# A change to a kernel

A Trainium2 kernel in raw Bass for eight cores. Each change is traced through the code before it is run; then its result is given, and at the end why.

## The inputs

From the reference program:

~~~python
kernel_name = 'mk_seq_postln_d1_jaxref_4096_555321'
def setup_inputs(seed: int = 0):
    np.random.seed(seed)
    _w = jnp.asarray
    def _L0_attn_setup():
        import jax, jax.numpy as jnp
        import numpy as np
        BLOCK_H = 32
        BLOCK_W = 32
        N_FEAT = 4096
        K_FEAT = 4096
        key = jax.random.key(seed)
        k1, k2, k3 = jax.random.split(key, 3)
        data = jax.random.normal(k1, (4, 1024, K_FEAT), dtype=jnp.float32)
        weight = jax.random.normal(k2, (N_FEAT, K_FEAT), dtype=jnp.float32) * 0.02
        nb, kb = (N_FEAT // BLOCK_H, K_FEAT // BLOCK_W)
        block_pattern = jax.random.randint(k3, (nb, kb), 0, 2, dtype=jnp.int32)
        mask = jnp.repeat(jnp.repeat(block_pattern, BLOCK_H, axis=0), BLOCK_W, axis=1)
        return {'data': data, 'weight': weight, 'mask': mask}
    _L0_attn_in = _L0_attn_setup()
    def _L0_ffn_setup():
        import jax, jax.numpy as jnp
        import numpy as np
        OUT, IN = (4096, 4096)
        PACKED = (OUT * IN + 1) // 2
        def _dequant_weight(weight_packed, scale, zero_point):
            low = (weight_packed & 15).astype(jnp.float32)
            high = (weight_packed >> 4 & 15).astype(jnp.float32)
            unpacked = jnp.stack([low, high], axis=1).reshape(-1)
            w = unpacked[:OUT * IN].reshape(OUT, IN)
            return (w - zero_point) * scale
        key = jax.random.key(seed)
        k1, k2, k3, k4, k5 = jax.random.split(key, 5)
        x = jax.random.normal(k1, (4, 2048, IN), dtype=jnp.float32)
        weight_packed = jax.random.randint(k2, (PACKED,), 0, 256, dtype=jnp.int32)
        scale = jax.random.uniform(k3, (OUT, 1), dtype=jnp.float32) * 0.01 + 0.0001
        zero_point = jax.random.uniform(k4, (OUT, 1), dtype=jnp.float32) * 8.0
        bias = jax.random.normal(k5, (OUT,), dtype=jnp.float32) * 0.02
        return {'x': x, 'weight_packed': weight_packed, 'scale': scale, 'zero_point': zero_point, 'bias': bias}
    _L0_ffn_in = _L0_ffn_setup()
    _d = {
        "L0_attn_data": _L0_attn_in["data"],
        "L0_attn_weight": _L0_attn_in["weight"],
        "L0_attn_mask": _L0_attn_in["mask"],
        "L0_ffn_weight_packed": _L0_ffn_in["weight_packed"],
        "L0_ffn_scale": _L0_ffn_in["scale"],
        "L0_ffn_zero_point": _L0_ffn_in["zero_point"],
        "L0_ffn_bias": _L0_ffn_in["bias"],
    }
    _x0 = _d["L0_attn_data"]
    _d["L0_attn_data"] = jax.random.normal(jax.random.fold_in(jax.random.key(seed), 1), (2, 4096, 4096), dtype=_x0.dtype)
    del _x0
    return _d
~~~

## The kernel

This version passes the check below. Parts that the changes do not touch are left out, as marked.

~~~python
import numpy as np
from contextlib import ExitStack
import concourse.bass as bass
import concourse.mybir as mybir
from concourse.bass_utils import run_bass_kernel_spmd
F32 = mybir.dt.float32
BF16 = mybir.dt.bfloat16
I32 = mybir.dt.int32
AF = mybir.ActivationFunctionType
ALU = mybir.AluOpType
AX = mybir.AxisListType
N_CORES = 8
KAPPA = 0.5 ** 0.5
def build_program(D, SC):
    assert D == 4096 and SC == 1024
    C = 32
    HW = 512
    NV0 = 1
    NCG = 8
    NCH = 8
    nc = bass.Bass("TRN2", target_bir_lowering=False,
                   dynamic_dma_scratch_size=1024)
    t_xk = nc.dram_tensor("xk", [NCG, 128, 4 * SC], F32, kind="ExternalInput")
    t_w0 = nc.dram_tensor("w0", [NCG, 128, 512 * NV0], F32, kind="ExternalInput")
    t_w1 = nc.dram_tensor("w1", [C - NV0, 2, 128, 2048], F32, kind="ExternalInput")
    t_mk = nc.dram_tensor("mk", [C, 2, 128, 2048], I32, kind="ExternalInput")
    t_pk = nc.dram_tensor("pk", [NCH, 8, 64, 2048], I32, kind="ExternalInput")
    t_szb = nc.dram_tensor("szb", [NCH, 3 * HW], F32, kind="ExternalInput")
    t_sh = nc.dram_tensor("sh", [128, 1], I32, kind="ExternalInput")
    t_out = nc.dram_tensor("out", [SC, D], F32, kind="ExternalOutput")
    with ExitStack() as st_:
        E = st_.enter_context
        xbuf = E(nc.sbuf_tensor("xbuf", [128, 2 * C * HW], BF16))
        hbuf = E(nc.sbuf_tensor("hbuf", [128, 2 * C * HW], BF16))
        ring = E(nc.sbuf_tensor("ring", [128, 20480], F32))
        acc = E(nc.sbuf_tensor("acc", [128, 3072], F32))
        ones = E(nc.sbuf_tensor("ones", [128, 128], F32))
        invd = E(nc.sbuf_tensor("invd", [128, 1], F32))
        one1 = E(nc.sbuf_tensor("one1", [128, 1], F32))
        epsk = E(nc.sbuf_tensor("epsk", [128, 1], F32))
        bmr = E(nc.sbuf_tensor("bmr", [128, 2 * 2 * C], F32))
        bm = E(nc.sbuf_tensor("bm", [128, 4 * C], F32))
        shs = E(nc.sbuf_tensor("shs", [128, 1], I32))
        epsc = E(nc.sbuf_tensor("epsc", [128, 1], F32))
        mv1 = E(nc.sbuf_tensor("mv1", [128, 16], F32))
        nv1 = E(nc.sbuf_tensor("nv1", [128, 8], F32))
        rr1 = E(nc.sbuf_tensor("rr1", [128, 8], F32))
        esum = E(nc.sbuf_tensor("esum", [128, 8], F32))
        st2 = E(nc.sbuf_tensor("st2", [128, 128], F32))
        red2 = E(nc.sbuf_tensor("red2", [128, 16], F32))
        mv2 = E(nc.sbuf_tensor("mv2", [128, 16], F32))
        nv2 = E(nc.sbuf_tensor("nv2", [128, 8], F32))
        rr2 = E(nc.sbuf_tensor("rr2", [128, 8], F32))
        nm2 = E(nc.sbuf_tensor("nm2", [128, 8], F32))
# ... lines 55 to 60 left out
        ps = [E(nc.psum_tensor("ps%d" % i, [128, HW], F32)) for i in range(8)]
        RB_WM, RB_WR, RB_MR = 0, 32768, 57344
        def f32_at(byte, n):
            return ring[:, byte // 4: byte // 4 + n]
        def i32_at(byte, n):
            return ring_i[:, byte // 4: byte // 4 + n]
        def bf_at(byte, n):
            return ring_bf[:, byte // 2: byte // 2 + n]
        def wm_w(v, c):
            o = 4096 * (v % 4) + 128 * c
            return ring_bf[:, o: o + 128]
        def xt(h, c):
            o = C * HW * h + HW * c
            return xbuf[:, o: o + HW]
        def ht(h, v):
            o = C * HW * h + HW * v
            return hbuf[:, o: o + HW]
        def slab(v):
            return bf_at(RB_WR + 1024 * v, HW) if v < 24 else bf_at(1024 * (v - 24), HW)
        def slab4(k):
            return bf_at(RB_WR + 4096 * k, 4 * HW) if k < 6 else bf_at(4096 * (k - 6), 4 * HW)
        def hct(j, n):
            o = 2 * D * (j // 2) + 2 * HW * n + j % 2
            return bass.AP(xbuf, o, [[2 * C * HW, 128], [2, HW]])
        def x2_cols(j, c0, cn):
            o = 2 * D * (j // 2) + 2 * c0 + j % 2
            return bass.AP(xbuf, o, [[2 * C * HW, 128], [2, cn]])
        def h_tok(h, v, j):
            o = C * HW * h + HW * v + 256 * (j // 2) + j % 2
            return bass.AP(hbuf, o, [[2 * C * HW, 128], [2, 128]])
        def acc_tok(o, j):
            return bass.AP(acc, o + 256 * (j // 2) + j % 2, [[3072, 128], [2, 128]])
        def stg_at(k):
            return 24576 // 4 + 1024 * (k % 2)
        def tmp(t):
            return f32_at(8192 + 2048 * t, HW)
        def fout(j, half):
            b = 16384 if j % 2 == 0 else RB_MR
            return f32_at(b + 8192 * half, 2048)
        def bcrow(n, r):
            o = 1536 * (n % 2) + HW * r
            return acc[:, o: o + HW]
        def acc_s(h):
            return acc[:, HW * h: HW * (h + 1)]
        def acc_q(h):
            return acc[:, SC + HW * h: SC + HW * (h + 1)]
        def acc_e(h):
            o = 2 * D * h + 3584
            return x_f[:, o: o + HW]
        def acc_e_tok(h, j):
            o = 2 * D * h + 3584 + 256 * (j // 2) + j % 2
            return bass.AP(x_f, o, [[C * HW, 128], [2, 128]])
        def sqb(i):
            return acc[:, 2 * SC + HW * (i % 2): 2 * SC + HW * (i % 2 + 1)]
        def junk(t):
            return bf_at(8192 + 2048 * t, HW)
        def idx(v, h):
            if v < C - 4:
                return 2 * v + h
            return 2 * (C - 4) + 4 * h + (v - (C - 4))
        vh = sorted(((v, h) for v in range(C) for h in range(2)), key=lambda a: idx(*a))
        def bank1(v, h):
            return (2 * v + h) % 8
        BANK2 = (2, 4, 6, 1, 5, 7, 0, 3)
        def sem(name):
            return E(nc.semaphore(name))
# ... lines 127 to 131 left out
        q_bc = [sem("q_rows%d" % i) for i in range(2)]
        q_tr = [sem("q_token_order%d" % i) for i in range(2 * NCH)]
        q_out = [sem("q_out%d" % i) for i in range(4)]
        s_cst = sem("s_constants")
        s_az = sem("s_acc_zeroed")
# ... lines 137 to 150 left out
        s_ln = sem("s_logvar1")
        s_r = sem("s_rstd1")
        s_cen = sem("s_h_centered")
        s_ea = sem("s_acc_centered")
        s_em = sem("s_centered_cols")
        s_es = sem("s_centered_sum")
        s_zs = sem("s_zero_scaled")
        s_tp = sem("s_h_blocks_turned")
        s_un = sem("s_unpacked")
        s_cast = sem("s_slab_cast")
        s_slab = sem("s_slab_free")
        s_g2 = sem("s_gemm2")
        s_a, s_b, s_c, s_x2 = sem("s_epi_scale"), sem("s_epi_zero"), sem("s_epi_res"), sem("s_epi_x2")
        s_q2 = sem("s_squares2")
        s_red2, s_mv2, s_nv2 = sem("s_sums2"), sem("s_means2"), sem("s_negvar2")
        s_ln2, s_r2, s_nm2 = sem("s_logvar2"), sem("s_rstd2"), sem("s_shift2")
        s_fa, s_fv = sem("s_final_scalar"), sem("s_final_vector")
        blk = E(nc.Block())
        @blk.sync
        def _(e):
            def load_mask(i):
                if i >= 3:
                    e.wait_ge(s_red, i - 2)
                e.dma_start(out=i32_at(RB_MR + 8192 * (i % 3), 2048),
                            in_=t_mk.ap()[i // 2, i % 2]).then_inc(q_m[i % 3], 16)
            def load_x(g):
                if g >= 4:
                    e.wait_ge(s_xc, g - 3)
                e.dma_start(out=hst[:, 4096 * (g % 4): 4096 * (g % 4 + 1)],
                            in_=t_xk.ap()[g]).then_inc(q_x[g % 4], 16)
            def load_w0(g):
                if g >= 3:
                    e.wait_ge(s_wf, g - 2)
                e.dma_start(out=f32_at(RB_WR + 8192 * (g % 3), 512 * NV0),
                            in_=t_w0.ap()[g]).then_inc(q_w[g % 3], 16)
            def load_w(v, j):
                i = NCG + 2 * (v - NV0) + j
                e.wait_ge(s_wf, i - 2)
                e.dma_start(out=f32_at(RB_WR + 8192 * (i % 3), 2048),
                            in_=t_w1.ap()[v - NV0, j]).then_inc(q_w[i % 3], 16)
            def load_rows(n):
                if n < 2:
                    e.wait_ge(s_st, 2)
                    e.wait_ge(s_mb, 2)
                    e.wait_ge(s_aq, 2 * C)
                else:
                    e.wait_ge(s_x2, 8 * (n - 1))
                e.dma_start(out=acc[:, 1536 * (n % 2): 1536 * (n % 2 + 1)],
                            in_=bass.AP(t_szb, 1536 * n, [[0, 128], [1, 1536]])
                            ).then_inc(q_bc[n % 2], 16)
            def move_h(n, h):
                k = 2 * n + h
                e.wait_ge(s_tp, k + 1)
                if n >= 7:
                    e.wait_ge(s_em, h + 1)
                o = stg_at(k)
                for a in range(4):
                    for b in range(4):
                        e.dma_start(
                            out=x_i[32 * b: 32 * b + 32, 2 * D * h: 2 * D * (h + 1)].rearrange(
                                "p (u n a w) -> p u n a w", u=2, n=NCH, a=4)[:, :, n, a, :],
                            in_=ring_i[32 * a: 32 * a + 32, o: o + 1024].rearrange(
                                "p (u b w) -> p u b w", u=2, b=4)[:, :, b, :]
                            ).then_inc(q_tr[k], 16)
            e.dma_start(out=shs[:], in_=t_sh.ap()).then_inc(q_sh, 16)
            for i in range(2 * NV0):
# ... lines 217 to 228 left out
            move_h(0, 1)
            for n in range(1, NCH):
                move_h(n, 0)
                if n >= 2:
                    load_rows(n)
                move_h(n, 1)
            for j in range(8):
                for half in range(2):
                    if j < 7:
                        e.wait_ge(s_fa, 2 * j + half + 1)
                    elif half == 0:
                        e.wait_ge(s_fv, 1)
                    else:
                        e.wait_ge(s_fa, 15)
                    e.dma_start(out=bass.AP(t_out, D * (256 * (j // 2) + j % 2) + 2048 * half,
                                            [[2 * D, 128], [1, 2048]]),
                                in_=fout(j, half)).then_inc(q_out[2 * (j % 2) + half], 16)
            for i in range(4):
                e.wait_ge(q_out[i], 64)
        @blk.gpsimd
        def _(e):
            e.memset(acc[:, 0: 2 * SC], 0.0).then_inc(s_az, 1)
            e.wait_ge(s_az, 1)
            def add_stats(i):
                v, h = vh[i]
                e.wait_ge(s_ev, i + 1)
                if v > 0:
                    e.wait_ge(s_as, idx(v - 1, h) + 1)
                e.tensor_tensor(acc_s(h), acc_s(h), ht(h, v), ALU.add).then_inc(s_as, 1)
                e.wait_ge(s_sq, i + 1)
                if v > 0:
                    e.wait_ge(s_aq, idx(v - 1, h) + 1)
                e.tensor_tensor(acc_q(h), acc_q(h), sqb(i), ALU.add).then_inc(s_aq, 1)
            def add_centered(h, v):
                e.wait_ge(s_cen, C * h + v + 1)
                if v == 1:
                    e.wait_ge(s_g1, 60 + 4 * h)
                    e.tensor_tensor(acc_e(h), ht(h, 0), ht(h, 1), ALU.add).then_inc(s_ea, 1)
                else:
                    e.wait_ge(s_ea, (C - 1) * h + v - 1)
                    e.tensor_tensor(acc_e(h), acc_e(h), ht(h, v), ALU.add).then_inc(s_ea, 1)
            def scale_zero(n):
                e.wait_ge(q_bc[n % 2], 16 * (n // 2 + 1))
                e.tensor_tensor(bcrow(n, 1), bcrow(n, 1), bcrow(n, 0), ALU.mult).then_inc(s_zs, 1)
            for i in range(2 * C - 4):
                add_stats(i)
            cuts = (1, 6, 11, 12, C)
            for t in range(4):
                add_stats(2 * C - 4 + t)
                for v in range(cuts[t], cuts[t + 1]):
                    add_centered(0, v)
            scale_zero(0)
            for v in range(1, C):
                add_centered(1, v)
            for n in range(1, NCH):
                scale_zero(n)
        @blk.vector
        def _(e):
            def reduce_mask(i):
                e.wait_ge(q_m[i % 3], 16 * (i // 3 + 1))
                src = i32_at(RB_MR + 8192 * (i % 3), 2048).rearrange("p (b n) -> p b n", b=2)
                e.tensor_reduce(bmr[:, 2 * i: 2 * i + 2], src, AX.X, ALU.add).then_inc(s_red, 1)
                e.wait_ge(s_red, i + 1)
                e.tensor_scalar(bm[:, 2 * i: 2 * i + 2], bmr[:, 2 * i: 2 * i + 2],
                                0.0, None, ALU.is_gt).then_inc(s_bm, 1)
            def cast_x(g):
                e.wait_ge(q_x[g % 4], 16 * (g // 4 + 1))
                dst = bass.AP(xbuf, 4 * g * HW,
                              [[2 * C * HW, 128], [HW, 4], [C * HW, 2], [1, HW]])
                src = hst[:, 4096 * (g % 4): 4096 * (g % 4 + 1)].rearrange(
                    "p (c h s) -> p c h s", h=2, s=HW)
                e.tensor_copy(dst, src).then_inc(s_xc, 1)
            def regroup_x(h, q):
                e.wait_ge(s_xc, NCG)
                o = C * HW // 2 * h + 64 * q
                pat = [[C * HW, 128], [1, 64], [HW // 2, C]]
                e.transpose(bass.AP(h_i, o, pat), bass.AP(x_i, o, pat)).then_inc(s_rt, 1)
            def evict(i):
                v, h = vh[i]
                e.wait_ge(s_g1, i + 1)
                e.wait_ge(s_rt, 4 * h + 4)
                e.tensor_tensor(ht(h, v), ps[bank1(v, h)][:, 0:HW], ht(h, v),
                                ALU.add).then_inc(s_ev, 1)
            def unpack(n, k):
                i = 8 * n + k
                e.wait_ge(q_pk[i % 3], 16 * (i // 3 + 1))
                t = i32_at(RB_MR + 8192 * (i % 3), 2048)
                e.tensor_scalar(t, t, shs[:, 0:1], 15, ALU.logical_shift_right,
                                ALU.bitwise_and).then_inc(s_un, 1)
            def center(h, v):
                e.wait_ge(s_mb, h + 1)
                m = ps[3 * h][:, 0:HW]
                if v == 0:
                    e.wait_ge(s_as, 60 + 4 * h)
                    e.wait_ge(s_sq, 60 + 4 * h)
                e.scalar_tensor_tensor(ht(h, v), ht(h, v), KAPPA, m, ALU.mult,
                                       ALU.subtract).then_inc(s_cen, 1)
            def turn_h(n, h):
                k = 2 * n + h
                e.wait_ge(s_cen, C * h + 4 * n + 4)
                if k < 2:
                    e.wait_ge(s_g1, 2 * C)
                else:
                    e.wait_ge(q_tr[k - 2], 256)
                e.transpose(bass.AP(ring_i, stg_at(k), [[20480, 128], [32, 4], [128, 8], [1, 32]]),
                            bass.AP(h_i, C * HW // 2 * h + HW // 2 * 4 * n,
                                    [[C * HW, 128], [256, 4], [32, 8], [1, 32]])
                            ).then_inc(s_tp, 1)
            def stats1(h):
                b = ps[2] if h == 0 else ps[5]
                e.wait_ge(s_st, h + 1)
                e.tensor_copy(mv1[:, 8 * h: 8 * h + 8], b[:, 0:8]).then_inc(s_sc, 1)
                e.wait_ge(s_sc, 3 * h + 1)
                e.tensor_tensor(nv1[:, 4 * h: 4 * h + 4], mv1[:, 8 * h: 8 * h + 4],
                                mv1[:, 8 * h: 8 * h + 4], ALU.mult).then_inc(s_sc, 1)
                e.wait_ge(s_sc, 3 * h + 2)
                e.tensor_tensor(nv1[:, 4 * h: 4 * h + 4], nv1[:, 4 * h: 4 * h + 4],
                                mv1[:, 8 * h + 4: 8 * h + 8], ALU.subtract).then_inc(s_sc, 1)
            def centered_sum(h):
                e.wait_ge(s_em, h + 1)
                b = ps[BANK2[4 * h]]
                e.tensor_copy(esum[:, 4 * h: 4 * h + 4], b[:, 0:4]).then_inc(s_es, 1)
            def epi_a(n, j, t):
                i = 8 * n + j
                e.wait_ge(s_g2, i + 1)
                e.wait_ge(q_bc[n % 2], 16 * (n // 2 + 1))
                if i < 4:
                    e.wait_ge(s_cen, 2 * C)
                else:
                    e.wait_ge(s_x2, i - 3)
                    e.wait_ge(s_q2, i - 3)
                e.tensor_tensor(tmp(t), ps[BANK2[j]][:, 0:HW], bcrow(n, 0),
                                ALU.mult).then_inc(s_a, 1)
            def epi_b(n, j, t):
                e.wait_ge(s_a, 8 * n + j + 1)
                e.wait_ge(s_es, j // 4 + 1)
                e.wait_ge(s_zs, n + 1)
                e.scalar_tensor_tensor(tmp(t), bcrow(n, 1), esum[:, j: j + 1], tmp(t),
                                       ALU.mult, ALU.subtract, reverse1=True).then_inc(s_b, 1)
            def epi_c(n, j, t):
                e.wait_ge(s_b, 8 * n + j + 1)
                e.wait_ge(q_tr[2 * n + j // 4], 256)
                e.tensor_tensor(tmp(t), tmp(t), hct(j, n), ALU.add).then_inc(s_c, 1)
            def epi_x2(n, j, t):
                e.wait_ge(s_c, 8 * n + j + 1)
                e.wait_ge(s_r, j // 4 + 1)
                e.scalar_tensor_tensor(hct(j, n), tmp(t), rr1[:, j: j + 1], bcrow(n, 2),
                                       ALU.mult, ALU.add,
                                       accum_out=st2[:, 16 * j + n: 16 * j + n + 1]
                                       ).then_inc(s_x2, 1)
            def stats2(j):
                e.wait_ge(s_q2, 8 * 7 + j + 1)
                e.wait_ge(s_x2, 8 * 7 + j + 1)
                e.tensor_reduce(red2[:, 2 * j: 2 * j + 2],
                                st2[:, 16 * j: 16 * j + 16].rearrange("p (k n) -> p k n", k=2),
                                AX.X, ALU.add).then_inc(s_red2, 1)
                e.wait_ge(s_red2, j + 1)
                e.tensor_scalar(mv2[:, 2 * j: 2 * j + 2], red2[:, 2 * j: 2 * j + 2],
                                1.0 / D, None, ALU.mult).then_inc(s_mv2, 1)
                e.wait_ge(s_mv2, j + 1)
                e.scalar_tensor_tensor(nv2[:, j: j + 1], mv2[:, 2 * j: 2 * j + 1],
                                       mv2[:, 2 * j: 2 * j + 1], mv2[:, 2 * j + 1: 2 * j + 2],
                                       ALU.mult, ALU.subtract).then_inc(s_nv2, 1)
            def shift2(j):
                e.wait_ge(s_r2, j + 1)
                e.tensor_scalar(nm2[:, j: j + 1], mv2[:, 2 * j: 2 * j + 1], rr2[:, j: j + 1],
                                -1.0, ALU.mult, ALU.mult).then_inc(s_nm2, 1)
            e.memset(ones[:], KAPPA / D).then_inc(s_cst, 1)
            e.memset(invd[:], 1.0 / D).then_inc(s_cst, 1)
            e.memset(one1[:], 1.0).then_inc(s_cst, 1)
            e.memset(epsk[:], 1e-5 * KAPPA * KAPPA).then_inc(s_cst, 1)
            e.memset(epsc[:], 1e-5).then_inc(s_cst, 1)
            for i in range(2 * NV0):
# ... lines 402 to 449 left out
            for v in range(9):
                center(0, v)
            evict(61)
            unpack(0, 6)
            unpack(0, 7)
            for v in range(9, 18):
                center(0, v)
            evict(62)
            stats1(0)
            for v in range(18, 27):
                center(0, v)
            evict(63)
            for v in range(27, C):
                center(0, v)
            stats1(1)
            turn_h(0, 0)
            for v in range(C):
                center(1, v)
            turn_h(0, 1)
            for n in range(NCH - 1):
                if n > 0:
                    for t in range(4):
                        epi_a(n - 1, 4 + t, t)
                unpack(n + 1, 0)
                unpack(n + 1, 1)
                unpack(n + 1, 2)
                if n == 1:
                    centered_sum(1)
                if n > 0:
                    for t in range(4):
                        epi_b(n - 1, 4 + t, t)
                    for t in range(4):
                        epi_c(n - 1, 4 + t, t)
                    for t in range(4):
                        epi_x2(n - 1, 4 + t, t)
                    turn_h(n, 1)
                for t in range(4):
                    epi_a(n, t, t)
                unpack(n + 1, 3)
                if n == 0:
                    centered_sum(0)
                for t in range(4):
                    epi_b(n, t, t)
                unpack(n + 1, 4)
                for t in range(4):
                    epi_c(n, t, t)
                unpack(n + 1, 5)
                for t in range(4):
                    epi_x2(n, t, t)
                unpack(n + 1, 6)
                unpack(n + 1, 7)
                turn_h(n + 1, 0)
            for t in range(4):
                epi_a(NCH - 2, 4 + t, t)
            for t in range(4):
                epi_b(NCH - 2, 4 + t, t)
            for t in range(4):
                epi_c(NCH - 2, 4 + t, t)
            for t in range(4):
                epi_x2(NCH - 2, 4 + t, t)
            n = NCH - 1
            turn_h(n, 1)
            for j in range(8):
                epi_a(n, j, j % 4)
                epi_b(n, j, j % 4)
                epi_c(n, j, j % 4)
                epi_x2(n, j, j % 4)
                stats2(j)
                shift2(j)
            e.wait_ge(s_nm2, 8)
            e.wait_ge(q_out[2], 48)
            e.tensor_scalar(fout(7, 0), x2_cols(7, 0, 2048), rr2[:, 7:8], nm2[:, 7:8],
                            ALU.mult, ALU.add).then_inc(s_fv, 1)
        @blk.scalar
        def _(e):
            def mask_w0(cg):
                e.wait_ge(q_w[cg % 3], 16 * (cg // 3 + 1))
                e.wait_ge(s_bm, 2 * NV0)
                for v in range(NV0):
                    for b in range(4):
                        src = f32_at(RB_WR + 8192 * (cg % 3) + 512 * (4 * v + b), 128
                                     ).rearrange("p (c n) -> p c n", n=32)
                        dst = bass.AP(ring_bf, 4096 * v + 512 * cg + 32 * b,
                                      [[40960, 128], [128, 4], [1, 32]])
                        i = e.mul(dst, src, bm[:, 4 * v + b: 4 * v + b + 1])
                i.then_inc(s_wf, 1)
            def mask_w(v):
# ... lines 537 to 539 left out
                for j in range(2):
                    w = NCG + 2 * (v - NV0) + j
                    e.wait_ge(q_w[w % 3], 16 * (w // 3 + 1))
                    for b in range(4):
                        src = f32_at(RB_WR + 8192 * (w % 3) + 2048 * b, 512
                                     ).rearrange("p (c n) -> p c n", n=32)
                        dst = bass.AP(ring_bf, 4096 * (v % 4) + 2048 * j + 32 * b,
                                      [[40960, 128], [128, 16], [1, 32]])
                        i = e.mul(dst, src, bm[:, 4 * v + b: 4 * v + b + 1])
                    i.then_inc(s_wf, 1)
            def square(i):
                v, h = vh[i]
                e.wait_ge(s_ev, i + 1)
                if i >= 2:
                    e.wait_ge(s_aq, i - 1)
                e.activation(sqb(i), ht(h, v), AF.Square).then_inc(s_sq, 1)
            def load_packed(i):
                if i < 3:
                    e.wait_ge(s_red, 2 * C)
                else:
                    e.wait_ge(s_cast, i - 2)
                e.dma_start(out=i32_at(RB_MR + 8192 * (i % 3), 2048),
                            in_=bass.AP(t_pk, i * 64 * 2048,
                                        [[2048, 64], [0, 2], [1, 2048]])
                            ).then_inc(q_pk[i % 3], 16)
            def cast(n, k):
                i = 8 * n + k
                e.wait_ge(s_un, i + 1)
                if n == 0:
                    e.wait_ge(s_wf, NCG + 2 * (C - NV0))
                    if k >= 6:
                        e.wait_ge(s_g1, 61)
                elif k < 7:
                    e.wait_ge(s_slab, 7 * (n - 1) + k + 1)
                else:
                    e.wait_ge(s_g2, 8 * n)
                e.copy(slab4(k), i32_at(RB_MR + 8192 * (i % 3), 2048)).then_inc(s_cast, 1)
                if i + 3 < 8 * NCH:
                    load_packed(i + 3)
            def rstd1(h):
                e.wait_ge(s_sc, 3 * h + 3)
                e.activation(nv1[:, 4 * h: 4 * h + 4], nv1[:, 4 * h: 4 * h + 4], AF.Ln,
                             bias=epsk[:], scale=-KAPPA * KAPPA).then_inc(s_ln, 1)
                e.wait_ge(s_ln, h + 1)
                e.activation(rr1[:, 4 * h: 4 * h + 4], nv1[:, 4 * h: 4 * h + 4], AF.Exp,
                             scale=-0.5).then_inc(s_r, 1)
            def square2(n, j):
                e.wait_ge(s_x2, 8 * n + j + 1)
                e.activation(junk(j % 4), hct(j, n), AF.Square,
                             accum_out=st2[:, 16 * j + 8 + n: 16 * j + 9 + n]).then_inc(s_q2, 1)
            e.wait_ge(s_cst, 5)
            for cg in range(NCG):
                mask_w0(cg)
            for v in range(NV0, 5):
                mask_w(v)
# ... lines 595 to 619 left out
            rstd1(1)
            for n in range(NCH - 1):
                if n > 0:
                    for t in range(4):
# ... lines 624 to 630 left out
            for t in range(4):
                square2(NCH - 2, 4 + t)
            for j in range(8):
                square2(NCH - 1, j)
                e.wait_ge(s_nv2, j + 1)
                e.activation(nv2[:, j: j + 1], nv2[:, j: j + 1], AF.Ln,
                             bias=epsc[:], scale=-1.0).then_inc(s_ln2, 1)
                e.wait_ge(s_ln2, j + 1)
                e.activation(rr2[:, j: j + 1], nv2[:, j: j + 1], AF.Exp,
                             scale=-0.5).then_inc(s_r2, 1)
                e.wait_ge(s_nm2, j + 1)
                for half in range(2):
                    if j == 7 and half == 0:
                        continue
                    if j == 0 and half == 1:
                        e.wait_ge(q_tr[14], 256)
                        e.wait_ge(q_tr[15], 256)
                    if j == 1:
                        e.wait_ge(s_cast, 64)
                    if j >= 2:
                        e.wait_ge(q_out[2 * (j % 2) + half], 16 * (j // 2))
                    e.activation(fout(j, half), x2_cols(j, 2048 * half, 2048), AF.Identity,
                                 bias=nm2[:, j: j + 1], scale=rr2[:, j: j + 1]).then_inc(s_fa, 1)
        @blk.tensor
        def _(e):
            def g1(v, c, h):
                i = e.matmul(ps[bank1(v, h)][:, 0:HW], wm_w(v, c), xt(h, c),
                             start=(c == 0), stop=(c == C - 1), skip_group_check=True)
                if c == C - 1:
                    i.then_inc(s_g1, 1)
            def run1(v, h):
                if v >= 4:
                    e.wait_ge(s_ev, idx(v - 4, h) + 1)
                for c in range(C):
                    if h == 0 and c % 16 == 0:
                        e.wait_ge(s_wf, NCG + 2 * (v - NV0) + c // 16 + 1)
                    g1(v, c, h)
            def mean_bcast(h):
                e.wait_ge(s_as, 60 + 4 * h)
                e.matmul(ps[3 * h][:, 0:HW], ones[:], acc_s(h), start=True, stop=True,
                         skip_group_check=True).then_inc(s_mb, 1)
            def stat_cols(h):
                b = ps[2] if h == 0 else ps[5]
                e.wait_ge(s_aq, 60 + 4 * h)
                for k in range(2):
                    for j in range(4):
                        i = e.matmul(b[:, 4 * k + j: 4 * k + j + 1],
                                     acc_tok(SC * k + HW * h, j),
                                     invd[:, 0:1], start=True, stop=True,
                                     skip_group_check=True)
                i.then_inc(s_st, 1)
            def sum_cols(h):
                b = ps[BANK2[4 * h]]
                e.wait_ge(s_ea, (C - 1) * (h + 1))
                e.wait_ge(s_a, 4 * h + 1)
                for j in range(4):
                    i = e.matmul(b[:, j: j + 1], acc_e_tok(h, j),
                                 one1[:], start=True, stop=True, skip_group_check=True)
                i.then_inc(s_em, 1)
            def g2(n, j, v):
                h = j // 4
                i = e.matmul(ps[BANK2[j]][:, 0:HW], h_tok(h, v, j % 4), slab(v),
                             start=(v == 0), stop=(v == C - 1), skip_group_check=True)
                if v == C - 1:
                    i.then_inc(s_g2, 1)
                return i
# ... lines 697 to 717 left out
            for n in range(NCH - 1):
                for g in range(2):
                    for v in range(C):
                        if g == 0 and v % 4 == 0:
                            e.wait_ge(s_cast, 8 * n + v // 4 + 1)
                        if n == 0:
                            e.wait_ge(s_cen, C * g + v + 1)
                        for t in range(4):
                            j = 4 * g + t
                            if v == 0:
                                if n > 0:
                                    e.wait_ge(s_a, 8 * (n - 1) + j + 1)
                                    if n == 1 and t == 0:
                                        e.wait_ge(s_es, g + 1)
                                elif g == 0:
                                    e.wait_ge(s_sc, 1)
                                    e.wait_ge(s_ev, 61)
                                else:
                                    e.wait_ge(s_sc, 4)
                                    e.wait_ge(s_ev, 64)
                                    if t == 3:
                                        e.wait_ge(s_cen, 2 * C)
                            i = g2(n, j, v)
                        if g == 1 and v % 4 == 3 and v < C - 1:
                            i.then_inc(s_slab, 1)
                        if n == 0 and g == 0 and v == 5:
                            mean_bcast(1)
                        if n == 0 and g == 0 and v == 9:
                            stat_cols(1)
                        if n == 0 and g == 1 and v == 8:
                            sum_cols(0)
                        if n == 1 and g == 0 and v == 22:
                            sum_cols(1)
            n = NCH - 1
            for j in range(8):
                e.wait_ge(s_a, 8 * (n - 1) + j + 1)
                for v in range(C):
                    if j == 0 and v % 4 == 0:
                        e.wait_ge(s_cast, 8 * n + v // 4 + 1)
                    g2(n, j, v)
    return nc
def host_prepare(D, SC, x, W, mask, packed, scale, zp, bias, n_cores):
    C = 32
# ... lines 761 to 772 left out
    szb = np.ascontiguousarray(
        np.stack([scale.reshape(-1), zp.reshape(-1), bias.reshape(-1)]).reshape(3, 8, 4, 4, 32).transpose(1, 0, 3, 2, 4)
    ).reshape(8, 1536).astype(np.float32, copy=False)
    sh = np.ascontiguousarray(((np.arange(128) % 2) * 4).astype(np.int32).reshape(128, 1))
# ... lines 777 to 785 left out
def kernel(L0_attn_data, L0_attn_weight, L0_attn_mask, L0_ffn_weight_packed,
           L0_ffn_scale, L0_ffn_zero_point, L0_ffn_bias):
    D = L0_attn_weight.shape[0]
    B, S, _ = L0_attn_data.shape
    SC = B * S // N_CORES
# ... lines 791 to 802 left out
~~~

## The check

Each version is built for the chip and then run in the instruction-level simulator with its race detector on. The run must end, and the outputs must be finite and agree with the reference within bounds. A version can fail by a data race, a semaphore race, a deadlock, NaN or inf, wrong values, a read of memory that it has not written, or a refusal by the build. The simulator fills memory that was never written with NaN and refuses most reads of bytes that still belong to an earlier tile. The race detector takes semaphore waits and drains, with what follows from them, as order. Queue order serves between TensorE's matmuls and transposes, except in the row-tile case below; on another engine it does not order a compute instruction's write after an earlier compute instruction's read, whatever the distance. It also counts as data races, when nothing orders them, two engines on one PSUM bank and 32-partition quadrant, reads included; two matmuls from different row tiles of one tiling mode into one bank and quadrant; and two Pool instructions in which different Q7 cores both read or both write the same 16 partitions, the cores being counted from each operand's start partition. A wait on an engine's compute instruction covers its earlier compute instructions. Most reads of SBUF or PSUM bytes last written under another tensor's name are refused, padding included.

## Change 1, to the kernel above

~~~diff
--- before.py
+++ after.py
@@ -97,6 +97,8 @@
         def fout(j, half):
             b = 16384 if j % 2 == 0 else RB_MR
             return f32_at(b + 8192 * half, 2048)
+        def out_cols(j, c0, cn):
+            return bass.AP(t_out, D * (256 * (j // 2) + j % 2) + c0, [[2 * D, 128], [1, cn]])
         def bcrow(n, r):
             o = 1536 * (n % 2) + HW * r
             return acc[:, o: o + HW]
@@ -112,6 +114,10 @@
             return bass.AP(x_f, o, [[C * HW, 128], [2, 128]])
         def sqb(i):
             return acc[:, 2 * SC + HW * (i % 2): 2 * SC + HW * (i % 2 + 1)]
+        def ures(n, j):
+            return f32_at(16384 + 2048 * (j % 4), HW) if n < NCH - 1 else tmp(2 + j % 2)
+        def tslot(n, j):
+            return j % 4 if n < NCH - 1 else j % 2
         def junk(t):
             return bf_at(8192 + 2048 * t, HW)
         def idx(v, h):
@@ -160,7 +166,7 @@
         s_cast = sem("s_slab_cast")
         s_slab = sem("s_slab_free")
         s_g2 = sem("s_gemm2")
-        s_a, s_b, s_c, s_x2 = sem("s_epi_scale"), sem("s_epi_zero"), sem("s_epi_res"), sem("s_epi_x2")
+        s_a, s_b, s_c, s_x2 = sem("s_epi_scaled"), sem("s_epi_zero"), sem("s_epi_res"), sem("s_epi_x2")
         s_q2 = sem("s_squares2")
         s_red2, s_mv2, s_nv2 = sem("s_sums2"), sem("s_means2"), sem("s_negvar2")
         s_ln2, s_r2, s_nm2 = sem("s_logvar2"), sem("s_rstd2"), sem("s_shift2")
@@ -232,19 +238,20 @@
                 if n >= 2:
                     load_rows(n)
                 move_h(n, 1)
-            for j in range(8):
+            for j in range(7):
                 for half in range(2):
-                    if j < 7:
-                        e.wait_ge(s_fa, 2 * j + half + 1)
-                    elif half == 0:
+                    if j == 6 and half == 0:
                         e.wait_ge(s_fv, 1)
                     else:
-                        e.wait_ge(s_fa, 15)
-                    e.dma_start(out=bass.AP(t_out, D * (256 * (j // 2) + j % 2) + 2048 * half,
-                                            [[2 * D, 128], [1, 2048]]),
+                        e.wait_ge(s_fa, 2 * j + half + 1 if j < 6 else 13)
+                    e.dma_start(out=out_cols(j, 2048 * half, 2048),
                                 in_=fout(j, half)).then_inc(q_out[2 * (j % 2) + half], 16)
+            for q in range(2):
+                e.wait_ge(s_fv, 2 + q)
+                e.dma_start(out=out_cols(7, 1024 * q, 1024),
+                            in_=fout(7, 0)[:, 1024 * q: 1024 * (q + 1)]).then_inc(q_out[2], 16)
             for i in range(4):
-                e.wait_ge(q_out[i], 64)
+                e.wait_ge(q_out[i], 64 if i < 2 else 80)
         @blk.gpsimd
         def _(e):
             e.memset(acc[:, 0: 2 * SC], 0.0).then_inc(s_az, 1)
@@ -348,34 +355,53 @@
                 e.wait_ge(s_em, h + 1)
                 b = ps[BANK2[4 * h]]
                 e.tensor_copy(esum[:, 4 * h: 4 * h + 4], b[:, 0:4]).then_inc(s_es, 1)
-            def epi_a(n, j, t):
+            def epi_scale(n, j):
                 i = 8 * n + j
                 e.wait_ge(s_g2, i + 1)
                 e.wait_ge(q_bc[n % 2], 16 * (n // 2 + 1))
-                if i < 4:
-                    e.wait_ge(s_cen, 2 * C)
-                else:
+                e.wait_ge(s_r, j // 4 + 1)
+                if n == NCH - 1:
+                    e.wait_ge(s_q2, 8 * n if j < 2 else i - 1)
+                elif i >= 4:
+                    e.wait_ge(s_q2, i - 3)
+                e.scalar_tensor_tensor(tmp(tslot(n, j)), ps[BANK2[j]][:, 0:HW], rr1[:, j: j + 1],
+                                       bcrow(n, 0), ALU.mult, ALU.mult).then_inc(s_a, 1)
+            def epi_zero(n, j):
+                i = 8 * n + j
+                if n == NCH - 1 and j < 2:
+                    e.wait_ge(s_q2, 8 * n)
+                elif n == NCH - 1:
+                    e.wait_ge(s_x2, i - 1)
+                elif i >= 4:
                     e.wait_ge(s_x2, i - 3)
-                    e.wait_ge(s_q2, i - 3)
-                e.tensor_tensor(tmp(t), ps[BANK2[j]][:, 0:HW], bcrow(n, 0),
-                                ALU.mult).then_inc(s_a, 1)
-            def epi_b(n, j, t):
-                e.wait_ge(s_a, 8 * n + j + 1)
                 e.wait_ge(s_es, j // 4 + 1)
                 e.wait_ge(s_zs, n + 1)
-                e.scalar_tensor_tensor(tmp(t), bcrow(n, 1), esum[:, j: j + 1], tmp(t),
+                e.wait_ge(q_tr[2 * n + j // 4], 256)
+                e.scalar_tensor_tensor(ures(n, j), bcrow(n, 1), esum[:, j: j + 1], hct(j, n),
                                        ALU.mult, ALU.subtract, reverse1=True).then_inc(s_b, 1)
-            def epi_c(n, j, t):
+            def epi_res(n, j):
                 e.wait_ge(s_b, 8 * n + j + 1)
-                e.wait_ge(q_tr[2 * n + j // 4], 256)
-                e.tensor_tensor(tmp(t), tmp(t), hct(j, n), ALU.add).then_inc(s_c, 1)
-            def epi_x2(n, j, t):
+                e.wait_ge(s_r, j // 4 + 1)
+                e.scalar_tensor_tensor(ures(n, j), ures(n, j), rr1[:, j: j + 1], bcrow(n, 2),
+                                       ALU.mult, ALU.add).then_inc(s_c, 1)
+            def epi_x2(n, j):
+                e.wait_ge(s_a, 8 * n + j + 1)
                 e.wait_ge(s_c, 8 * n + j + 1)
-                e.wait_ge(s_r, j // 4 + 1)
-                e.scalar_tensor_tensor(hct(j, n), tmp(t), rr1[:, j: j + 1], bcrow(n, 2),
+                e.scalar_tensor_tensor(hct(j, n), tmp(tslot(n, j)), 1.0, ures(n, j),
                                        ALU.mult, ALU.add,
                                        accum_out=st2[:, 16 * j + n: 16 * j + n + 1]
                                        ).then_inc(s_x2, 1)
+            def scale_group(n, g):
+                for j in range(4 * g, 4 * g + 4):
+                    epi_scale(n, j)
+            def residual_group(n, g):
+                for j in range(4 * g, 4 * g + 4):
+                    epi_zero(n, j)
+                for j in range(4 * g, 4 * g + 4):
+                    epi_res(n, j)
+            def x2_group(n, g):
+                for j in range(4 * g, 4 * g + 4):
+                    epi_x2(n, j)
             def stats2(j):
                 e.wait_ge(s_q2, 8 * 7 + j + 1)
                 e.wait_ge(s_x2, 8 * 7 + j + 1)
@@ -384,15 +410,17 @@
                                 AX.X, ALU.add).then_inc(s_red2, 1)
                 e.wait_ge(s_red2, j + 1)
                 e.tensor_scalar(mv2[:, 2 * j: 2 * j + 2], red2[:, 2 * j: 2 * j + 2],
-                                1.0 / D, None, ALU.mult).then_inc(s_mv2, 1)
+                                -1.0 / D, None, ALU.mult).then_inc(s_mv2, 1)
                 e.wait_ge(s_mv2, j + 1)
                 e.scalar_tensor_tensor(nv2[:, j: j + 1], mv2[:, 2 * j: 2 * j + 1],
                                        mv2[:, 2 * j: 2 * j + 1], mv2[:, 2 * j + 1: 2 * j + 2],
-                                       ALU.mult, ALU.subtract).then_inc(s_nv2, 1)
-            def shift2(j):
+                                       ALU.mult, ALU.add).then_inc(s_nv2, 1)
+            def finish_cols(j, c0, cn):
                 e.wait_ge(s_r2, j + 1)
-                e.tensor_scalar(nm2[:, j: j + 1], mv2[:, 2 * j: 2 * j + 1], rr2[:, j: j + 1],
-                                -1.0, ALU.mult, ALU.mult).then_inc(s_nm2, 1)
+                e.wait_ge(q_out[2 * (j % 2)], 48)
+                e.tensor_scalar(fout(j, 0)[:, c0: c0 + cn], x2_cols(j, c0, cn),
+                                mv2[:, 2 * j: 2 * j + 1], rr2[:, j: j + 1],
+                                ALU.add, ALU.mult).then_inc(s_fv, 1)
             e.memset(ones[:], KAPPA / D).then_inc(s_cst, 1)
             e.memset(invd[:], 1.0 / D).then_inc(s_cst, 1)
             e.memset(one1[:], 1.0).then_inc(s_cst, 1)
@@ -461,65 +489,55 @@
             evict(63)
             for v in range(27, C):
                 center(0, v)
-            stats1(1)
+            for v in range(C):
+                if v == 16:
+                    stats1(1)
+                center(1, v)
             turn_h(0, 0)
-            for v in range(C):
-                center(1, v)
             turn_h(0, 1)
             for n in range(NCH - 1):
                 if n > 0:
-                    for t in range(4):
-                        epi_a(n - 1, 4 + t, t)
+                    scale_group(n - 1, 1)
                 unpack(n + 1, 0)
                 unpack(n + 1, 1)
                 unpack(n + 1, 2)
                 if n == 1:
                     centered_sum(1)
+                    residual_group(0, 1)
                 if n > 0:
-                    for t in range(4):
-                        epi_b(n - 1, 4 + t, t)
-                    for t in range(4):
-                        epi_c(n - 1, 4 + t, t)
-                    for t in range(4):
-                        epi_x2(n - 1, 4 + t, t)
+                    x2_group(n - 1, 1)
                     turn_h(n, 1)
-                for t in range(4):
-                    epi_a(n, t, t)
+                    residual_group(n, 0)
+                scale_group(n, 0)
                 unpack(n + 1, 3)
                 if n == 0:
                     centered_sum(0)
-                for t in range(4):
-                    epi_b(n, t, t)
+                    residual_group(0, 0)
                 unpack(n + 1, 4)
-                for t in range(4):
-                    epi_c(n, t, t)
+                x2_group(n, 0)
                 unpack(n + 1, 5)
-                for t in range(4):
-                    epi_x2(n, t, t)
                 unpack(n + 1, 6)
                 unpack(n + 1, 7)
                 turn_h(n + 1, 0)
-            for t in range(4):
-                epi_a(NCH - 2, 4 + t, t)
-            for t in range(4):
-                epi_b(NCH - 2, 4 + t, t)
-            for t in range(4):
-                epi_c(NCH - 2, 4 + t, t)
-            for t in range(4):
-                epi_x2(NCH - 2, 4 + t, t)
+                if n > 0:
+                    residual_group(n, 1)
             n = NCH - 1
+            scale_group(n - 1, 1)
+            x2_group(n - 1, 1)
             turn_h(n, 1)
+            epi_zero(n, 0)
+            epi_res(n, 0)
             for j in range(8):
-                epi_a(n, j, j % 4)
-                epi_b(n, j, j % 4)
-                epi_c(n, j, j % 4)
-                epi_x2(n, j, j % 4)
+                epi_scale(n, j)
+                epi_x2(n, j)
+                if j < 7:
+                    epi_zero(n, j + 1)
+                    epi_res(n, j + 1)
                 stats2(j)
-                shift2(j)
-            e.wait_ge(s_nm2, 8)
-            e.wait_ge(q_out[2], 48)
-            e.tensor_scalar(fout(7, 0), x2_cols(7, 0, 2048), rr2[:, 7:8], nm2[:, 7:8],
-                            ALU.mult, ALU.add).then_inc(s_fv, 1)
+                if j == 6:
+                    finish_cols(6, 0, 2048)
+            finish_cols(7, 0, 1024)
+            finish_cols(7, 1024, 1024)
         @blk.scalar
         def _(e):
             def mask_w0(cg):
@@ -585,7 +603,7 @@
                              scale=-0.5).then_inc(s_r, 1)
             def square2(n, j):
                 e.wait_ge(s_x2, 8 * n + j + 1)
-                e.activation(junk(j % 4), hct(j, n), AF.Square,
+                e.activation(junk(tslot(n, j)), hct(j, n), AF.Square,
                              accum_out=st2[:, 16 * j + 8 + n: 16 * j + 9 + n]).then_inc(s_q2, 1)
             e.wait_ge(s_cst, 5)
             for cg in range(NCG):
@@ -638,19 +656,35 @@
                 e.wait_ge(s_ln2, j + 1)
                 e.activation(rr2[:, j: j + 1], nv2[:, j: j + 1], AF.Exp,
                              scale=-0.5).then_inc(s_r2, 1)
+                e.mul(nm2[:, j: j + 1], rr2[:, j: j + 1],
+                      mv2[:, 2 * j: 2 * j + 1]).then_inc(s_nm2, 1)
                 e.wait_ge(s_nm2, j + 1)
-                for half in range(2):
-                    if j == 7 and half == 0:
-                        continue
-                    if j == 0 and half == 1:
-                        e.wait_ge(q_tr[14], 256)
-                        e.wait_ge(q_tr[15], 256)
+                if j < 6:
                     if j == 1:
                         e.wait_ge(s_cast, 64)
-                    if j >= 2:
-                        e.wait_ge(q_out[2 * (j % 2) + half], 16 * (j // 2))
-                    e.activation(fout(j, half), x2_cols(j, 2048 * half, 2048), AF.Identity,
-                                 bias=nm2[:, j: j + 1], scale=rr2[:, j: j + 1]).then_inc(s_fa, 1)
+                    for half in range(2):
+                        if j == 0 and half == 1:
+                            e.wait_ge(q_tr[14], 256)
+                            e.wait_ge(q_tr[15], 256)
+                        if j >= 2:
+                            e.wait_ge(q_out[2 * (j % 2) + half], 16 * (j // 2))
+                        e.activation(fout(j, half), x2_cols(j, 2048 * half, 2048), AF.Identity,
+                                     bias=nm2[:, j: j + 1],
+                                     scale=rr2[:, j: j + 1]).then_inc(s_fa, 1)
+                elif j == 6:
+                    e.wait_ge(q_out[1], 48)
+                    e.activation(fout(6, 1), x2_cols(6, 2048, 2048), AF.Identity,
+                                 bias=nm2[:, 6:7], scale=rr2[:, 6:7]).then_inc(s_fa, 1)
+                else:
+                    e.wait_ge(q_out[3], 48)
+                    for q in range(2):
+                        e.activation(fout(7, 1)[:, 1024 * q: 1024 * (q + 1)],
+                                     x2_cols(7, 2048 + 1024 * q, 1024), AF.Identity,
+                                     bias=nm2[:, 7:8], scale=rr2[:, 7:8]).then_inc(s_fa, 1)
+            for q in range(2):
+                e.wait_ge(s_fa, 14 + q)
+                e.dma_start(out=out_cols(7, 2048 + 1024 * q, 1024),
+                            in_=fout(7, 1)[:, 1024 * q: 1024 * (q + 1)]).then_inc(q_out[3], 16)
         @blk.tensor
         def _(e):
             def g1(v, c, h):
@@ -746,7 +780,7 @@
                             stat_cols(1)
                         if n == 0 and g == 1 and v == 8:
                             sum_cols(0)
-                        if n == 1 and g == 0 and v == 22:
+                        if n == 1 and g == 0 and v == 30:
                             sum_cols(1)
             n = NCH - 1
             for j in range(8):
~~~

### Trace

1. Hunks, in order.
- `out_cols`: output access pattern helper. `ures(n, j)`: ring bytes 16384 + 2048*(j%4) for n < 7, else `tmp(2 + j % 2)`. `tslot`: j%4, else j%2.
- Semaphore name string of `s_a` only.
- Sync output loop: 7 rows, then two 1024-column pieces of row 7; final waits 64, 64, 80, 80 on `q_out`.
- Vector epilogue re-split: `epi_scale` (`s_a`), `epi_zero` (`s_b`), `epi_res` (`s_c`), `epi_x2` (`s_x2`).
- `stats2` sign flipped; `shift2` gone; `finish_cols` on Vector, `s_fv` 1 to 3.
- `stats1(1)` and `turn_h(0, 0)` moved; main loop reordered.
- `square2` junk slot by `tslot`.
- Scalar: `nm2` by `e.mul`; output of rows 6 and 7 changed; two DMAs on its queue with `q_out[3]`.
- `sum_cols(1)` at v == 30.

2. Is the new algebra the old one? Old: (G*scale - zs*esum + h)*rr + bias. New: `epi_scale` gives G*rr*scale; `epi_zero` with `reverse1=True` gives h - zs*esum; `epi_res` gives that times rr plus bias; `epi_x2` adds. It agrees. `epi_scale` has one PSUM tensor input, which VectorE allows.

3. Can `ures` for n < 7 clobber live bytes? It covers 16384 to 24575. These were GEMM1 weights (slot 2), read by the PE; `turn_h(0, 0)` waits `s_g1` 64 earlier on Vector. Staging begins at 24576, `tmp` ends at 16384, and `slab` above 24 ends at 8192. Reuse: `epi_zero(1,0)`, i=8, waits `s_x2` 5, so i=4, the last reader of slot 0, is done. `fout(0,0)` shares the bytes, but Scalar writes it after `s_x2` 57 and `s_nv2` 1, past every such reader. Closed.

4. Are `tmp` slots safe without the `s_x2` wait in `epi_scale`? For i=12, `s_q2` >= 9 says square 8 is done, and that square waited `s_x2` 9. So both users of slot 0 are done. The dropped `s_cen` 2C guarded no byte named here; `s_g2` covers the PE weight reads. For n=7: j=0 and 1 wait `s_q2` 56; j=2 (i=58) waits `s_q2` 57, so square 56 is done. `ures(7,2)` is `tmp(2)`, and `epi_zero` waits `s_x2` 57, past its reader i=56. Closed.

5. Do counts still follow index order? `s_b` and `s_c`: (0,0-3), (0,4-7) at n=1, then (1,0-3), (1,4-7) at the end of n=1, and so on to (6,4-7), then row by row. `s_a` and `s_x2` also ascend. At n=3, `residual_group(3,0)` needs `q_tr[6]`, produced after `turn_h(3,0)` at the end of n=2, and `s_zs` 4; `load_rows(3)` waits `s_x2` 16, while 24 have been issued. `residual_group(3,1)` follows `turn_h(3,1)`. Row reuse is covered because all reads for chunk n-2 precede its last `epi_x2`. Closed.

6. Does `sum_cols(1)` at v=30 make a cycle? Before it, the PE needs `s_cast` 16, meaning `cast(1,7)`. The Scalar order is partly left out. However, Vector issues `unpack(2,2)` (packed load 18, issued by `cast(1,7)`) before x2 of (0,4-7) in the passing version too, so that cast cannot sit behind `square2(0,4)`. `s_a` 5 comes from `scale_group(0,1)` ahead of `centered_sum(1)`. Bank 5 is rewritten only after `s_es` 2. Closed.

7. Does the later `stats1(1)` stall anything? It waits `s_st` 2, from the PE at n=0, g=0, v=9, which needs `s_cen` 10 of half 0. `center(1,0)` needs `s_mb` 2, at v=5. The PE needs `s_sc` 4 only at g=1. Scalar's `rstd1(1)` waits `s_sc` 6, issued during `center(1,*)`; the Scalar instructions before it are left out, but nothing in half 1's centring waits on `s_r`. Closed.

8. Output counts: `s_fa` is 12 after j=5, 13 for (6,1), then 14 and 15. `s_fv` 1 is (6,0), 2 and 3 are row 7. `q_out[0]` and `q_out[1]` total 64; `q_out[2]` and `q_out[3]` total 48 + 32 = 80. Before each 48 is met only three transfers exist, and row 7's pieces follow that wait. No ambiguous wait and no cycle: `finish_cols(6)` needs output (4,0), issued after `s_fa` 9.

9. Signs: `mv2` = (-mean, -E2); `nv2` = mean² + (-E2) = -var; Ln with `scale=-1.0` fits. `finish_cols` computes (x - mean)*rr, and waits `s_r2`. Values agree.

10. Who orders the operands of the new `nm2`? On Scalar:
`e.activation(rr2[:, j: j + 1], nv2[:, j: j + 1], AF.Exp, scale=-0.5).then_inc(s_r2, 1)`
and immediately
`e.mul(nm2[:, j: j + 1], rr2[:, j: j + 1], mv2[:, 2 * j: 2 * j + 1]).then_inc(s_nm2, 1)`.
`mv2` is ordered by `e.wait_ge(s_nv2, j + 1)`. For `rr2` the last wait on Scalar is `e.wait_ge(s_ln2, j + 1)`, before the Exp; it says nothing of the Exp's completion. The next, `e.wait_ge(s_nm2, j + 1)`, comes after the mul. The removed path had Vector's `shift2` wait `s_r2` j+1 before reading `rr2`; that wait went with it, and the mul did not receive one.

11. Does Scalar queue order close this? The check takes waits and drains as order, and grants queue order between TensorE's matmuls and transposes, except in the row-tile case. The Trainium skill's VectorE page says the drain between ops does not make a same-engine read-after-write safe, with a [P,1] statistic measured stale, and names a ScalarE accumulator output read by the next op as well. The neighbouring Ln to Exp pair does carry a wait on `s_ln2`. Here the write and the read of `rr2[:, j]` are adjacent with nothing between, for j=0 to 7. The suspicion stands: an unordered read after write on every trip.

12. Weighing: slots, counts, banks and algebra close; the only fault is the read of `rr2` by `e.mul` without a wait on `s_r2`. It is certain on every schedule and first met at j=0 of the last chunk. The forecast is a data race on `rr2`, reported by the race detector before any value comparison.

Verdict before the run: it fails with a data race (chance of passing: 5 in 100).

### Result

The version failed with a data race.

~~~text
RaceCondition: Single-core race (core 0)
READ(rr2) without proper synchronization with prior op WRITE(rr2) which is Activation instruction #535, but this READ is only synchronized with Activation instructions through #534.
Prior Instruction I-4187 : ACT Activation out=[dt.float32@rr2_set:[[8, 128], [1, 1]]] in=[dt.float32@nv2_set:[[8, 128], [1, 1]], 0, -0.5, 0] func=ActivationFunctionType.Exp  update:S[s_rstd2]++1
Current Instruction I-4188 : ACT Activation out=[dt.float32@nm2_set:[[8, 128], [1, 1]]] in=[dt.float32@rr2_set:[[8, 128], [1, 1]], 0, dt.float32@mv2_set:[[16, 128], [1, 1]], 0] func=ActivationFunctionType.Identity  update:S[s_shift2]++1
~~~

## Trying a fix

Step 10 found this. I-4187 is the Exp writing `rr2` and raising `s_rstd2` (`s_r2`); I-4188 is the new `e.mul` reading it, ordered only through Activation #534, not #535. The repair must supply a wait on `s_r2` for `j + 1` before the mul.

~~~diff
--- before.py
+++ after.py
@@ -657,4 +657,5 @@
                 e.activation(rr2[:, j: j + 1], nv2[:, j: j + 1], AF.Exp,
                              scale=-0.5).then_inc(s_r2, 1)
+                e.wait_ge(s_r2, j + 1)
                 e.mul(nm2[:, j: j + 1], rr2[:, j: j + 1],
                       mv2[:, 2 * j: 2 * j + 1]).then_inc(s_nm2, 1)
~~~

Exp number j raises `s_r2` to `j + 1` just before the wait, so the wait is always met and the mul reads a finished `rr2`. The later Identity activations read `rr2` behind the same wait. No count or space changes. The remaining risk is a fault in the reordered epilogue, partly resting on left-out Scalar lines, that the first stop hid; slots, output counts and signs recount cleanly. Chance of passing: 90 in 100.

The patched version passed the check.

The pass confirms that the added wait closes the race on `rr2` and that the check finds no second fault behind it; the patched version was not run on a chip. The patch cures the fault and keeps the whole change. The forecast says itself that the epilogue rests partly on left-out Scalar lines.

## Why change 1 failed

The stated check decides the case: semaphore waits and drains are order, and between compute instructions queue order serves only between TensorE's matmuls and transposes, except in the row-tile case. Before the change Vector's `shift2` read `rr2` behind `e.wait_ge(s_r2, j + 1)`, and Scalar then waited for `s_nm2`.

A chip is likely harmed too: the Trainium skill's VectorE page reports, on trn2, a ScalarE accumulator output read stale as the next op's `scale` operand. That is a neighbouring case: here `rr2` is an ordinary output read as the mul's input.

The trace in hindsight. Steps 10 and 11 decided it, and both hold. Steps 6 and 7 rested partly on left-out Scalar lines; both said so, and step 6 inferred the packed-load order. The patched version keeps `ures`, `tslot`, the new counts and `sum_cols(1)` at v == 30, so those doubts are settled for the simulator, not for the chip.

To carry over. When a computation moves to the engine that produces its operand, check that the old wait on that producer's semaphore, or another wait or drain that gives the same order, stands between the write and the read, since under this check queue order on an engine other than TensorE does not order a read after a write.
